# A change to a kernel

A Trainium2 kernel in Tile. Each change is traced through the code before it is run; then its result is given, and at the end why.

## The inputs

From the reference program:

~~~python
kernel_name = 'mk_cond_seq_d4_seqx_r4_11be6b'
~~~

The reference program's inputs, by name, type and shape:

~~~text
x: float32 [16, 256, 288]
cond_1152: float32 [16, 288]
L0_cond_P: float32 [288, 64]
L0_cond_W: float32 [2016, 288]
L0_cond_b: float32 [2016]
L1_cond_W_qkv: float32 [288, 864]
L1_cond_b_qkv: float32 [864]
L1_cond_W_proj: float32 [288, 288]
L1_cond_b_proj: float32 [288]
L1_cond_W_fc1: float32 [288, 1152]
L1_cond_b_fc1: float32 [1152]
L1_cond_W_fc2: float32 [1152, 288]
L1_cond_b_fc2: float32 [288]
L1_cond_W_ada: float32 [288, 1728]
L1_cond_b_ada: float32 [1728]
L2_cond_qkv_w: float32 [288, 864]
L2_cond_qkv_b: float32 [864]
L2_cond_out_w: float32 [288, 288]
L2_cond_out_b: float32 [288]
L2_cond_w1: float32 [288, 1152]
L2_cond_b1: float32 [1152]
L2_cond_w2: float32 [1152, 288]
L2_cond_b2: float32 [288]
L2_cond_ada_w: float32 [288, 1728]
L2_cond_ada_b: float32 [1728]
L3_cond_w_qkv: float32 [288, 864]
L3_cond_b_qkv: float32 [864]
L3_cond_w_proj: float32 [288, 288]
L3_cond_b_proj: float32 [288]
L3_cond_w_fc1: float32 [288, 1152]
L3_cond_b_fc1: float32 [1152]
L3_cond_w_fc2: float32 [1152, 288]
L3_cond_b_fc2: float32 [288]
L3_cond_w_ada: float32 [288, 1728]
L3_cond_b_ada: float32 [1728]
~~~

## The kernel

This version passes the check below. Parts that the changes do not touch are left out, as marked.

~~~python
# ... lines 1 to 3 stand in the diff
from concourse import mybir
from concourse.masks import make_identity
F32 = mybir.dt.float32
F32R = mybir.dt.float32r
BF16 = mybir.dt.bfloat16
F16 = mybir.dt.float16
AF = mybir.ActivationFunctionType
ALU = mybir.AluOpType
AX = mybir.AxisListType
PSUM = bass.MemoryType.PSUM
DRAM = bass.MemoryType.DRAM
C, T, H, HD, FF = 288, 256, 16, 18, 1152
P = 128
SM = 18 ** -0.5
NOSYNC = mybir.DependencyInfo(mybir.DependencyClass.NoSync, mybir.DependencyReason.DATA)
# ... lines 19 to 34 stand in the diff
        E = ctx.enter_context
        self.const = E(tc.tile_pool(name="const", bufs=1))
        self.wp = E(tc.tile_pool(name="wp", bufs=1))
        self.stp = E(tc.tile_pool(name="stp", bufs=2))
        self.xp = E(tc.tile_pool(name="xp", bufs=3))
        self.gp = E(tc.tile_pool(name="gp", bufs=2))
        self.xnp = E(tc.tile_pool(name="xnp", bufs=3))
        self.hp = E(tc.tile_pool(name="hp", bufs=3))
        self.qkp = E(tc.tile_pool(name="qkp", bufs=1))
        self.ep = E(tc.tile_pool(name="ep", bufs=4))
        self.glp = E(tc.tile_pool(name="glp", bufs=1))
# ... lines 46 to 53 stand in the diff
        nc, const = self.nc, self.const
        self.ident = const.tile([P, P], F32, name="ident")
        make_identity(nc, self.ident)
# ... lines 57 to 75 left out
        self.qs, self.ks, self.vv = [], [], []
        for i in range(4):
            q = const.tile([P, 4, T], F32R, name=f"qs{i}")
            k = const.tile([P, 4, T], F32R, name=f"ks{i}")
            v = const.tile([P, 2, H, 56], BF16, name=f"vv{i}") if i < self.NV else None
            self.qs.append(q)
            self.ks.append(k)
            if v is not None:
                self.vv.append(v)
        self.siT = const.tile([P, 3, 16], F32, name="siT")
        sh = [const.tile([P, 2, 5, 32], F32R, name=f"shT{i}") for i in range(2)]
        self.shT = [sh[i % 2] for i in range(self.NL)]
        self.scT = [const.tile([P, 2, 3, 16], F32, name=f"scT{i}") for i in range(self.NL)]
        self.xd = [self.dr.tile([self.NB * T, C], F32, name=f"xd{i}") for i in range(self.NL)]
        self.gd = [self.dr.tile([16, 2, C], F32, name=f"gd{i}") for i in range(self.NL)]
        self.qd = [self.dr.tile([2, 64, 16, T], F32, name=f"qd{i}") for i in range(2)]
    def ones(self):
        o = self.ep.tile([P, 2, T], F32, name="one1", tag="e32")
        i = self.nc.vector.memset(o, 1.0)
        if self.late:
            self.tc.add_manual_dep(i.ins, self.late, NOSYNC, reason="after what others wait for")
# ... lines 97 to 99 left out
        for v in self.vv:
            self.nc.vector.tensor_copy(v[:, :, :, 54:55], self.one.unsqueeze(2).unsqueeze(3).to_broadcast([P, 2, H, 1]))
    def silu(self, cond, Ws):
        self.Ws, nc = Ws, self.nc
        self.L = [dict() for _ in range(self.NL)]
        c = self.stage()[:16, 0:C]
        nc.sync.dma_start(c, cond)
# ... lines 107 to 113 stand in the diff
        nc.vector.tensor_copy(self.siT[0:32, 2, :], ps[0:32, 32:48])
        nc.vector.memset(self.siT[32:33, 2, :], 1.0)
    def stage(self):
        return self.stp.tile([P, 864], F32, name="st", tag="st")
    def split(self, hi, lo, src):
        self.nc.scalar.copy(hi, src)
        self.nc.vector.tensor_sub(lo, src, hi)
    def split_w(self, l, hi, lo, src):
        self.nc.scalar.copy(hi, src)
# ... lines 123 to 138 stand in the diff
        for j in range(6):
            h, a = divmod(j, 3)
            cs = slice(j * C, j * C + C)
            st = self.stage().rearrange("p (k c) -> p k c", k=3)
# ... lines 143 to 154 stand in the diff
                continue
# ... lines 156 to 162 stand in the diff
                nc.vector.tensor_scalar(self.scT[l][:, h, 0:2], v[:, 0:2], 1.0, None, ALU.add)
                for r in rep:
                    nc.vector.tensor_scalar(self.scT[l][r, h, 2], v[0:32, 2], 1.0, None, ALU.add)
                continue
            s4 = self.shT[l][:, h, 0:4].rearrange("p (k a) (d b) -> p k a d b", a=2, d=2)
            s5 = self.shT[l][:, h, 4].rearrange("p (d b) -> p d b", d=2)
            v2, v3 = v[:, 0:2].unsqueeze(2).to_broadcast([P, 2, 2, 16]), v[0:32, 2:3].to_broadcast([32, 2, 16])
            nc.vector.tensor_copy(s4[:, :, 0], v2)
            nc.vector.tensor_sub(s4[:, :, 1], v2, s4[:, :, 0])
            for r in rep:
                nc.vector.tensor_copy(s5[r], v3)
            nc.vector.scalar_tensor_tensor(s5[rep[2]], v3, 1.0, s5[rep[2]], ALU.mult, ALU.subtract)
    def prep_in(self, l, h, w, c0, n, W, b, perm=0):
        nc = self.nc
        cs = slice(c0, c0 + n)
        st = self.stage()[:, 0:3 * n].rearrange("p (k c) -> p k c", k=3)
        nc.sync.dma_start(st[:, 0:2], W[0:256, cs].rearrange("(k p) c -> p k c", p=128))
        for r in range(3):
            nc.sync.dma_start(st[r * 32:r * 32 + 32, 2], W[256:288, cs])
        nc.sync.dma_start(st[96:128, 2], b[cs].unsqueeze(0).to_broadcast([32, n]))
        if perm:
            st = st.rearrange("p k (r a d) -> p k d a r", a=2, d=HD)
            j = c0 // C
            parts = [(w[:, :, o:o + 16 * m].rearrange("p k (d a r) -> p k d a r", a=2, r=8), st[:, :, d:d + m], slice(o, o + 16 * m), slice(16 * d, 16 * d + 16 * m))
                     for o, d, m in ((256 * j, 0, 16), (512 + 32 * j, 16, 2))]
        else:
            parts = [(w[:, :, cs], st, cs, slice(0, n))]
        for wv, sv, _, _ in parts:
            for k in range(2):
# ... lines 192 to 211 stand in the diff
            yield from f(0)
    def weights(self, l, name, shape):
        w = self.L[l].get(name)
        if w is None:
            w = self.L[l][name] = self.L[l - 1][name] if l else self.wp.tile(shape, F32R, name=name, tag=name)
        return w
    def prep_q(self, l):
        wq = self.weights(l, "wq", [P, 5, 3 * C])
        for j in range(2):
            yield from self.prep_in(l, 0, wq, j * C, C, self.Ws[l]["qkv"], self.Ws[l]["b_qkv"], 1)
    def prep_v(self, l):
        wq = self.weights(l, "wq", [P, 5, 3 * C])
        yield from self.prep_in(l, 0, wq, 2 * C, C, self.Ws[l]["qkv"], self.Ws[l]["b_qkv"])
    def prep_o(self, l):
        nc, W = self.nc, self.Ws[l]
        wo = self.weights(l, "wo", [P, 5, C])
        st = self.stage()
        nc.sync.dma_start(st[:, 0:576].rearrange("p (k c) -> p k c", k=2), W["proj"][0:256].rearrange("(k p) c -> p k c", p=128))
        for r in range(3):
            nc.sync.dma_start(st[r * 32:r * 32 + 32, 576:864], W["proj"][256:288])
        nc.sync.dma_start(st[96:128, 576:864], W["b_proj"].unsqueeze(0).to_broadcast([32, C]))
        s3 = st.rearrange("p (k c) -> p k c", k=3)
        w4 = wo[:, 0:4, :].rearrange("p (k a) c -> p k a c", a=2)
        self.split_w(l, w4[:, :, 0], w4[:, :, 1], s3[:, 0:2])
# ... lines 236 to 242 stand in the diff
            yield from self.prep_in(l, 1, w1, 256 * j, 256 if j < 4 else 128, self.Ws[l]["fc1"], self.Ws[l]["b_fc1"])
    def prep_2(self, l):
        nc, W = self.nc, self.Ws[l]
        w2 = self.weights(l, "w2", [P, 2, 9, C])
        w2b = self.weights(l, "w2b", [P, C])
        for k in range(3):
            st = self.stage()
            s3 = st.rearrange("p (k c) -> p k c", k=3)
            nc.sync.dma_start(s3, W["fc2"][k * 384:k * 384 + 384].rearrange("(k p) c -> p k c", p=128))
            self.split_w(l, w2[:, 0, k * 3:k * 3 + 3], w2[:, 1, k * 3:k * 3 + 3], s3)
# ... lines 253 to 264 stand in the diff
                nc.tensor.transpose(p0v[:, k, t * 128:t * 128 + 128], src[:, t, k * 128:k * 128 + 128], self.ident)
        for t in range(2):
            nc.tensor.transpose(p1[:96, t * 128:t * 128 + 128], src[:, t, 256:352], self.ident)
        p1 = p1[:, 0:256]
        if scale is None:
            h4 = hT[:, 0:4].rearrange("p (k a) t -> p k a t", a=2)
            self.split(h4[:, :, 0], h4[:, :, 1], p0v)
            nc.scalar.copy(hT[0:96, 4], p1[0:96])
            nc.vector.scalar_tensor_tensor(hT[64:96, 4], p1[64:96], 1.0, hT[64:96, 4], ALU.mult, ALU.subtract)
        else:
            for k in range(2):
                s = scale[:, k, b:b + 1]
                nc.scalar.activation(hT[:, 2 * k], p0v[:, k], AF.Copy, scale=s)
                nc.vector.scalar_tensor_tensor(hT[:, 2 * k + 1], p0v[:, k], s, hT[:, 2 * k], ALU.mult, ALU.subtract)
            nc.scalar.activation(hT[0:96, 4], p1[0:96], AF.Copy, scale=scale[0:96, 2, b:b + 1])
            nc.vector.scalar_tensor_tensor(hT[64:96, 4], p1[64:96], scale[64:96, 2, b:b + 1], hT[64:96, 4], ALU.mult, ALU.subtract)
        nc.vector.tensor_copy(hT[96:128, 4], self.oh[96:128, b:b + 1].to_broadcast([32, T]))
    def layernorm(self, x):
# ... lines 283 to 292 left out
        xn = self.xnp.tile([P, 2, 352], F32, name="xn", tag="xn")
        nb = self.smp.tile([P, 2], F32, name="nb")
        nc.vector.scalar_tensor_tensor(nb, mv[:, :, 0], -1.0, rs, ALU.mult, ALU.mult)
        for t in range(2):
            nc.scalar.activation(xn[:, t, 0:288], x[:, t], AF.Identity, bias=nb[:, t:t + 1], scale=rs[:, t:t + 1])
        self.rep3(xn)
        return xn
    def rep3(self, xn):
        self.nc.vector.tensor_copy(xn[:, :, 288:352].rearrange("p t (r c) -> p t r c", r=2),
                                   xn[:, :, 256:288].unsqueeze(2).to_broadcast([P, 2, 2, 32]))
    def s1(self, g):
        nc, b, l = self.nc, g["b"], g["l"]
        x = g.get("xt")
        if x is None:
            x = self.xp.tile([P, 2, C], F32, name="x", tag="x", bufs=2)
            nc.sync.dma_start(x, self.xsrc(l)[b * T:b * T + T].rearrange("(t p) c -> p t c", p=128))
# ... lines 309 to 315 stand in the diff
        qk = [self.qkp.tile([P, 5, T], F32R, name=f"qk{i}", tag=f"qk{i}") for i in range(2)]
# ... lines 317 to 323 stand in the diff
                    nc.tensor.matmul(ps[:r, m * 256:m * 256 + 256], L["wq"][:, k, c0:c0 + r], hT[:, a], start=i == 0, stop=i == 6)
            psv = ps[:r, 0:mn * 256].rearrange("p (m t) -> p m t", m=mn)
            self.split(qk[0][:r, m0:m0 + mn], qk[1][:r, m0:m0 + mn], psv)
# ... lines 327 to 330 left out
    def store_rows(self, qd, hl, j, m0):
        v = qd[0:54].rearrange("(i d) x t -> i (d x) t", i=3)
        for i, src in enumerate(hl):
            at = ((slice(0, 3, 2), slice(1, 2)), (slice(0, 2), slice(2, 3)))[j][i]
            n = 2 - i
            if m0 < 4:
                dst = v[at, 0:256].rearrange("i (m p) t -> p i m t", p=128)
                src = src[:, m0:m0 + 2]
                for k in range(n):
                    self.nc.sync.dma_start(dst[:, k], src)
            else:
                for k in range(n):
                    self.nc.sync.dma_start(v[at, 256:288][k], src[32 * j:32 * j + 32, 4])
    def s1v(self, g):
# ... lines 345 to 351 stand in the diff
            r1 = self.tmp.tile([P, H, HD], F32, name="r1", tag="t1", bufs=4)
            nc.scalar.copy(vv[:, t, :, 0:18], pv)
            nc.vector.tensor_sub(r1, pv, vv[:, t, :, 0:18])
            nc.scalar.copy(vv[:, t, :, 18:36], r1)
            nc.gpsimd.tensor_sub(vv[:, t, :, 36:54], r1, vv[:, t, :, 18:36])
            yield
    def stacks(self, g, half):
        j = (g["i"] % 2) * 2 + half
        return self.qs[j], self.ks[j]
    def load_stacks(self, g):
        v = self.qd[g["i"] % 2].rearrange("j r (a hf p) t -> j a hf r (p t)", a=2, hf=2)
        for half in range(2):
            for par in range(2):
                for j, dst in enumerate(self.stacks(g, half)):
                    self.nc.sync.dma_start(dst.bitcast(F32)[64 * par:64 * par + 64].rearrange("r p t -> r (p t)"), v[j, par, half])
            yield
    def s2(self, g):
        nc = self.nc
        for p in range(8):
# ... lines 371 to 384 stand in the diff
                for par in range(2):
                    nc.sync.dma_start(qs.bitcast(F32)[64 * par + 54:64 * par + 55].rearrange("o p (q t) -> o (p q) t", q=2), nm[8 * par:8 * par + 8].bitcast(F32))
# ... lines 387 to 417 stand in the diff
                pf = po.rearrange("p q h c -> p (q h) c")
                nc.vector.tensor_reduce(s.rearrange("p q h d -> p (q h) d"), pf[:, :, 0:54].rearrange("p h (a d) -> p h d a", a=3), AX.X, ALU.add)
                nc.vector.reciprocal(rc, po[:, :, :, 54])
                ov = o[:, :, (p // 2) * 72:(p // 2) * 72 + 72].rearrange("p q (h d) -> p q h d", h=4)
                nc.gpsimd.tensor_mul(ov, s, rc.unsqueeze(3).to_broadcast([P, 2, 4, HD]))
            if p == 7:
                self.rep3(o)
# ... lines 425 to 431 stand in the diff
        nc.vector.tensor_mul(d, ps, gt)
        (nc.gpsimd if e in self.POOL_ADD else nc.vector).tensor_add(g["x"][:, t], g["x"][:, t], d)
    def gate(self, g, h):
        gt = self.gp.tile([P, C], F32, name="gt", tag="gt")
        self.nc.sync.dma_start(gt, self.gd[g["l"]][g["b"], h].unsqueeze(0).to_broadcast([P, C]))
        return gt
    def s4(self, g):
        b = g["b"]
        x = g["x"] = self.xp.tile([P, 2, C], F32, name="xr", tag="xr", bufs=2)
# ... lines 441 to 447 stand in the diff
            yield
    def s5a(self, g):
        L = self.L[g["l"]]
# ... lines 451 to 464 stand in the diff
                    nc.tensor.matmul(ps[:, m * 256:m * 256 + 256], L["w1"][:, k, c0:c0 + 128], hT[:, a], start=i == 0, stop=i == 6)
            psv = ps[:, 0:mn * 256].rearrange("p (m t) -> p m t", m=mn)
# ... lines 467 to 471 left out
    def s6(self, g):
        nc, b = self.nc, g["b"]
        gh, gl, L = g["gh"], g["gl"], self.L[g["l"]]
        gt = self.gate(g, 1)
        for t in range(2):
            s = slice(t * 128, t * 128 + 128)
            mm = [(self.ohr[96:128, b:b + 1].to_broadcast([32, 128]), L["w2b"][96:128])]
            for k in range(9):
                mm += [(gh[:, k, s], L["w2"][:, 0, k]), (gh[:, k, s], L["w2"][:, 1, k]), (gl[:, k, s], L["w2"][:, 0, k])]
# ... lines 481 to 484 left out
    def act(self, kind, g, ins):
        if kind != self.run_kind:
            self.run_kind, self.run_prev, self.run_cur = kind, self.run_cur, []
        if self.run_prev:
            self.tc.add_manual_dep(ins.ins, self.run_prev[-1].ins.name, NOSYNC, reason="table runs")
# ... lines 490 to 497 stand in the diff
        return self.out if l == self.NL - 1 else self.xd[l + 1]
    def run(self, out):
        self.out = out
        gs = []
        for l in range(self.NL):
            for b in range(self.NB):
# ... lines 504 to 556 stand in the diff
class Stream:
    def __init__(self, fn, n, lead, sub, gs):
        self.fn, self.n, self.lead, self.sub, self.gs = fn, n, lead, sub, gs
    def start(self, first):
        self.p = (first + self.lead) * self.n + self.sub
    def done(self):
        return self.p >= self.n * len(self.gs)
    def step(self):
        i, k = divmod(self.p, self.n)
        self.p += 1
        if not 0 <= i < len(self.gs):
            return None
        g = self.gs[i]
        if k == 0:
            self.gen = self.fn(g)
        r = next(self.gen, 0)
        self.k = k
        if k == self.n - 1:
            assert next(self.gen, 0) == 0
        return g
class Kern(Net):
    NSQ = 6
    LAG = 7
    def l0_setup(self, ctx, x, P_, Wp, bp):
        self.x_in, self.P_, self.Wp, self.bp = x, P_, Wp, bp
        self.UT = self.const.tile([P, C], F32, name="UT")
# ... lines 583 to 589 stand in the diff
        up = self.xp.tile([P, 8, 64], F32, name="up", tag="x", bufs=2)
        vd = self.dr.tile([16, 2048], F32, name="vd")
        sp = self.xnp.tile([P, 5, 16], F32R, name="sp", tag="xn")
        si2 = self.gp.tile([P, 16], F32, name="si2", tag="gt")
        s4 = sp[:, 0:4].rearrange("p (k a) b -> p k a b", a=2)
        nc.scalar.copy(s4[:, :, 0], self.siT[:, 0:2])
        nc.vector.tensor_sub(s4[:, :, 1], self.siT[:, 0:2], s4[:, :, 0])
# ... lines 597 to 601 left out
        sk = self.xnp.tile([P, 2, 64], F32, name="sk", tag="xn")
# ... lines 603 to 613 left out
        def spread(dst, src):
            for par in range(2):
                for o, c, h in ((0, 0, 0), (0, 32, 1), (32, 32, 0)):
# ... lines 617 to 623 stand in the diff
            for hf in range(2):
                ch = slice(hf * 1024, hf * 1024 + 1024)
# ... lines 626 to 630 left out
            for j in range(4):
                c = slice(j * 512, j * 512 + 512)
                pj = ps[j][0:16]
                if k < 2:
                    nc.scalar.copy(ws[:, 0, c], w[:, c])
                    (nc.vector if j == 3 else nc.gpsimd).tensor_sub(ws[:, 1, c], w[:, c], ws[:, 0, c])
                    for i, (x, y) in enumerate(((0, 0), (1, 0), (0, 1))):
                        nc.tensor.matmul(pj, sp[:, 2 * k + x], ws[:, y, c], start=k + i == 0, stop=False)
                else:
                    nc.scalar.copy(ws[0:96, 0, c], w[0:96, c])
                    (nc.vector if j % 2 else nc.gpsimd).tensor_sub(ws[32:64, 0, c], w[32:64, c], ws[32:64, 0, c])
                    nc.tensor.matmul(pj, sp[0:96, 4], ws[0:96, 0, c], start=False, stop=True)
# ... lines 643 to 648 left out
        spread(up, lambda par, h: vd[:, h * 1024:h * 1024 + 1024].rearrange("(r a) (i j) -> a i r j", a=2, i=32)[par])
# ... lines 650 to 652 left out
        for hf in range(2):
            pt = self.pp(hf)
            for r in range(4):
                nc.tensor.transpose(pt[:64, r * 128:r * 128 + 128], up[:, hf * 4 + r, :], self.ident)
            pv = pt[0:64].rearrange("p (r a i) -> p r a i", r=4, a=2)
            for par in range(2):
                s = slice(64 * par, 64 * par + 64)
                nc.vector.tensor_sub(A[s, hf * 4:hf * 4 + 4], up[s, hf * 4:hf * 4 + 4], pv[:, :, par])
        self.A = A
    def expm(self):
# ... lines 663 to 665 left out
        yield from self.skew()
        self.skewed = True
        A = self.A
        big = lambda: self.hp.tile([P, 8, 2, 64], F32, name="s", tag="hT")
# ... lines 670 to 675 left out
        def blocks(bd, src, h):
            for par in range(2):
                r = slice(64 * par, 64 * par + 64)
                nc.scalar.copy(bd[r, h, 64 * par:64 * par + 64], src[r])
        def prod(bd, rhs, w, use):
            last = None
            for i, h in enumerate(halves):
                ps = self.pp(i)
                for k in range(4):
                    nc.tensor.matmul(ps[:, k * w:k * w + w], bd[:, h.start + k], rhs[:, h.start + k], start=True, stop=True)
                    yield
                    if k == 1 and last:
                        use(*last)
                last = h, ps[:, 0:4 * w].rearrange("p (i w) -> p i w", i=4)
            use(*last)
# ... lines 691 to 693 left out
        for h in halves:
            nc.scalar.mul(x[:, h], A[:, h], 2.0 ** -n)
            blocks(bds[0], x[:, h], h)
        def use(h, ps):
            nc.scalar.mul(y[:, h], ps, -1.0)
            blocks(bds[1], y[:, h], h)
        yield from prod(bds[0], x, 64, use)
        def use(h, ps):
# ... lines 702 to 706 left out
        yield from prod(bds[1], y, 64, use)
        def use(h, ps):
            stt(asc[0][:, h], ps[:, :, 0:64], 6 / 5040, asc[0][:, h])
            stt(asc[1][:, h], ps[:, :, 64:128], 24 / 40320, asc[1][:, h])
        yield from prod(bds[2], bsc.rearrange("p r a j -> p r (a j)"), 128, use)
        def use(h, ps):
            stt(s[:, h, 0], ps, -1 / 6, x[:, h])
            blocks(bds[2], s[:, h, 0], h)
        yield from prod(bds[0], asc[0], 64, use)
        yield from prod(bds[1], asc[1], 64, lambda h, ps: stt(s[:, h, 1], ps, 1 / 12, y[:, h]))
        for k in range(n):
            t = big()
            def use(h, ps):
# ... lines 720 to 724 left out
            yield from prod(bds[(k + 1) % 2 if k else 2], s.rearrange("p r a j -> p r (a j)"), 128, use)
            s = t
        nc.vector.scalar_tensor_tensor(self.ET, s[:, :, 0], -(2.0 ** n), s[:, :, 1], ALU.mult, ALU.add)
    def qr(self):
        nc = self.nc
        LAG, BL = self.LAG, 4
        qb = self.xp.tile([P, 7, 64], F32, name="qb", tag="xr", bufs=2)
# ... lines 732 to 738 stand in the diff
        i64 = self.ident[0:64, 0:64]
        nc.vector.tensor_copy(S[:, 0], g[:64, 0:64])
        nc.vector.tensor_copy(S[:, 1], i64)
        qt = [self.tmp.tile([64, C], F32, name=f"qt{i}", tag="t1", bufs=4) for i in range(4)]
        ri, sg = qt[0][:, 0:64], qt[1][:, 0:64]
        rs, scr, sn = qt[2][:, 0:128].rearrange("p (a j) -> p a j", a=2), qt[2][:, 128:192], qt[2][:, 192:256]
        rq, sq = rs[:, 0], rs[:, 1]
        Tt = qt[3][:, 0:64]
        qc = self.xp.tile([64, 2, 64], F32, name="qc", tag="xr", bufs=2)
        msk, Wm = qc[:, 0], qc[:, 1]
# ... lines 749 to 755 stand in the diff
        nc.scalar.copy(Tt, ps[:64, 0:64])
        c2 = self.smp.tile([64, 2, BL], F32, name="c2", bufs=1)
        nc.vector.memset(c2[:, 0], 0.5)
        nc.vector.memset(c2[:, 1], -0.5)
        u = [self.smp.tile([64, 1], F32, name=f"u{i}", bufs=1) for i in range(6)]
        Sf = S.rearrange("p a j -> p (a j)")
# ... lines 762 to 782 left out
        def elim(j):
# ... lines 784 to 789 left out
            stt(Sf[:, j + 1:j + 65], b[:64, 1:65], u[1], Sf[:, j + 1:j + 65], ALU.mult, ALU.add)
            if j % BL == BL - 1:
# ... lines 792 to 798 stand in the diff
                for f in both:
                    next(f)
            yield
        kd = self.smp.tile([64, 1], F32, name="kd", bufs=1)
        nc.vector.tensor_mul(scr, sg, rq)
# ... lines 804 to 818 stand in the diff
        self.late = nc.vector.tensor_copy(self.U[0:32, 2], w[0:32, 128:192]).ins.name
    def s0(self, g):
        if g["l"]:
            return
        nc, b = self.nc, g["b"]
        par = b % 2
# ... lines 825 to 837 stand in the diff
                nc.tensor.transpose(p0v[:, k, t * 128:t * 128 + 128], xt[:, t, k * 128:k * 128 + 128], self.ident)
            nc.tensor.transpose(p1[:32, t * 128:t * 128 + 128], xt[:, t, 256:288], self.ident)
        xT = self.xnp.tile([P, 2, 352], F32, name="xT", tag="xn")
        xT1 = self.tmp.tile([32, T], F32, name="xT1", tag="t1", bufs=4)
# ... lines 842 to 848 stand in the diff
        zT = self.tmp.tile([64, T], F32, name="zT", tag="t1", bufs=4)
# ... lines 850 to 856 stand in the diff
                nc.sync.dma_start(self.xd[0][b * T:b * T + T].rearrange("(t p) c -> p t c", p=128), xt)
            yield
    PLAN = "00221112111101110010202222222220222222212122222222222222222032222122122322222222", "00110000000101101111111111111111111111011310111111111311211111113111111111111111"
    MAN = (0, 1)
    def before(self):
        a, b, c = self.q, self.expm(), self.prep()
        E = mybir.EngineType
        with self.tc.manual_schedule(engines={(E.PE, E.DVE, E.Activation, E.Pool)[i] for i in self.MAN}) if self.MAN else self.tc.high_priority(0):
            for m, n in zip(*self.PLAN):
                with self.tc.high_priority():
                    next(a, 0)
                for g, r in ((b, m), (c, n)):
                    for _ in range(int(r)):
                        next(g, 0)
            for g in (a, b, c):
                drain(g)
    def whole(self, ctx, cond, x, P_, Wp, bp, Ws, out):
        self.l0_setup(ctx, x, P_, Wp, bp)
        self.q = self.qr()
        next(self.q)
# ... lines 877 to 885 left out
def kernel(**inputs):
    from contextlib import ExitStack
    import numpy as np
    import concourse.bacc as bacc
    from concourse.bass_utils import run_bass_kernel_spmd
# ... lines 891 to 897 left out
    B = x.shape[0]
    give("x", x.reshape(B * T, C))
    give("cond", np.asarray(inputs["cond_1152"]))
    give("P", np.asarray(inputs["L0_cond_P"]))
    W, b = np.asarray(inputs["L0_cond_W"]), np.asarray(inputs["L0_cond_b"])
# ... lines 903 to 905 left out
    Wp, bp = np.zeros((C, 2048), W.dtype), np.zeros(2048, b.dtype)
    Wp[:, at], bp[at] = W.T, b
# ... lines 908 to 914 left out
    out = nc.dram_tensor("out_0_dram", (B * T, C), F32, kind="ExternalOutput").ap()
    with tile.TileContext(nc, schedule_with_timeline_sim=True) as tc:
        with ExitStack() as ctx:
            net = Kern(ctx, tc, B, len(Ws))
            net.whole(ctx, args["cond"], args["x"], args["P"], args["Wp"], args["bp"], Ws, out)
    r = run_bass_kernel_spmd(nc, [arrays], core_ids=[0])
    return np.asarray(r.results[0]["out_0_dram"]).reshape(B, T, C)
~~~

## The check

Each version is built for the chip and then run in the instruction-level simulator with its race detector on. The run must end, and the outputs must be finite and agree with the reference within bounds. A version can fail by a data race, a semaphore race, a deadlock, NaN or inf, wrong values, a read of memory that it has not written, or a refusal by the build. The simulator fills memory that was never written with NaN and refuses most reads of bytes that still belong to an earlier tile. Tile gives a tile its slot at its first write; tiles of one tag take their slots in the order in which the code first writes them, while other ready work may be reordered; a deadlock over slots is found when the kernel is built. The race detector takes semaphore waits and drains, with what follows from them, as order. Queue order serves between TensorE's matmuls and transposes, except in the row-tile case below; on another engine it does not order a compute instruction's write after an earlier compute instruction's read, whatever the distance. It also counts as data races, when nothing orders them, two engines on one PSUM bank and 32-partition quadrant, reads included; two matmuls from different row tiles of one tiling mode into one bank and quadrant; and two Pool instructions in which different Q7 cores both read or both write the same 16 partitions, the cores being counted from each operand's start partition. A wait on an engine's compute instruction covers its earlier compute instructions. Most reads of SBUF or PSUM bytes last written under another tensor's name are refused, padding included.

## Change 1, to the kernel above

~~~diff
--- before.py
+++ after.py
@@ -1,3 +1,4 @@
+from contextlib import ExitStack
 from itertools import chain
 import concourse.bass as bass
 import concourse.tile as tile
@@ -19,16 +20,16 @@
 class Net:
     NV = 3
     late = None
-    ORDER = "G Q Z D B Q A O Q Z O B A O V Z B A P V B Z N L B F B Z A P A L A F B B N A G G A G G"
-    LEAD = dict(P=(3, 0), Q=(2, 0), V=(1, 1), L=(1, 1), A=(1, 0), B=(0, 0), O=(-1, 0), N=(-1, 0), G=(-2, 4), F=(-2, 0), Z=(4, 0))
-    ORDER0, S0 = "D Q G Z B Q O Q Z B A O B V V A P L O B B A Z F Z P B L N Z A B B F N A A G G A A G G", 12
-    BANKS = dict(a=2, b=2, o=2, g=2)
-    BANK = dict(Qt="g", Ot="g", Nt="o", Q="g", V="g", A="a", M="a", B="b", W="g", F="g", G="g", Zf="g", Zt="g", Zz="g", Zd="g", prep="a")
-    BANK0 = dict(Qt="g", Ot="g", Nt="o", Q="g", V="g", A="a", M="a", B="b", W="a", F="g", G="g", Zf="g", Zt="g", Zz="g", Zd="a", prep="a")
+    ORDER = ("S A O Q Z Z  S A W O Q  S A W O Q V Z  S A W F Z L  S A W V N P  S A W F Z"
+             "  S A W N D  S A W D L  G P G W G G G")
+    LEAD = dict(P=(3, 0), Q=(2, 0), V=(2, 0), L=(2, 0), A=(1, 0), S=(0, 0), W=(0, 0), O=(-1, 0), N=(-1, 0), G=(-1, 0), F=(-2, 0), Z=(4, 0))
+    BANKS0 = dict(a=2, b=2, o=2, g=2)
+    BANKS = dict(b=2, o=2, g=4)
     DVE_LO = (1, 5, 10, 12)
     POOL_ADD = (0, 2, 3)
     GROUP = False
-    RATE, RATE0, DN = 1, 1, 3
+    RATE = 1
+    MANUAL = ("PE",)
     def __init__(self, ctx, tc, NB, NL):
         self.tc, self.nc, self.NB, self.NL = tc, tc.nc, NB, NL
         nc = self.nc
@@ -46,8 +47,9 @@
         self.smp = E(tc.tile_pool(name="smp", bufs=2))
         self.tmp = E(tc.tile_pool(name="tmp", bufs=2))
         self.dr = E(tc.tile_pool(name="dr", bufs=1, space=DRAM))
-        self.ps = {k: E(tc.tile_pool(name=f"ps_{k}", bufs=n, space=PSUM)) for k, n in self.BANKS.items()}
-        self.bk = self.BANK
+        self.pctx = ExitStack()
+        self.ps = {k: self.pctx.enter_context(tc.tile_pool(name=f"ps_{k}", bufs=n, space=PSUM)) for k, n in self.BANKS0.items()}
+        self.E = E
         self.run_kind, self.run_prev, self.run_cur = None, [], []
         self.consts()
     def consts(self):
@@ -107,7 +109,7 @@
         s = self.stage()[:16, 0:C]
         nc.scalar.activation(s, c, AF.Sigmoid)
         nc.vector.tensor_mul(s, s, c)
-        ps = self.bank("Q")
+        ps = self.bank()
         for k, (o, n) in enumerate(((0, 128), (128, 128), (256, 32))):
             nc.tensor.transpose(ps[:n, k * 16:k * 16 + 16], s[:, o:o + n], self.ident[:16, :16])
         nc.vector.tensor_copy(self.siT[:, 0:2, :], ps[:, 0:32].rearrange("p (k b) -> p k b", k=2))
@@ -123,16 +125,13 @@
         self.sub_w(l, lo, src, hi)
     def sub_w(self, l, lo, src, hi):
         (self.nc.vector if l else self.nc.gpsimd).tensor_sub(lo, src, hi)
-    def bank(self, use, k=None):
-        k = k or self.bk[use]
+    def bank(self, k="g"):
         return self.ps[k].tile([P, 512], F32, name=k, tag=k)
-    def spare(self, l):
-        return self.bank("prep") if l else self.bank(None, "b")
     def bias_rows(self, dst, src):
         o = src.start_partition()
         self.nc.scalar.activation(dst, src, AF.Copy, scale=self.msgn[o:o + 32])
-        yield
         self.nc.vector.scalar_tensor_tensor(dst, src, self.m2[o:o + 32], dst, ALU.mult, ALU.add)
+    DELAY = 6
     def prep_ada(self, l):
         nc, W = self.nc, self.Ws[l]
         i16 = self.ident[:16, :16]
@@ -143,12 +142,15 @@
             nc.sync.dma_start(st[:, 0:2], W["ada"][0:256, cs].rearrange("(k p) c -> p k c", p=128))
             nc.sync.dma_start(st[0:32, 2], W["ada"][256:288, cs])
             nc.sync.dma_start(st[32:33, 2], W["b_ada"][cs].unsqueeze(0))
-            ps = self.spare(l)
+            for _ in range(self.DELAY if l else 0):
+                yield
+            ps = self.bank() if l else self.bank("b")
             if a == 2:
                 for c in (slice(0, 144), slice(144, 288)):
                     for k, n in enumerate((128, 128, 33)):
                         nc.tensor.matmul(ps[:16, c], self.siT[:n, k, :], st[:n, k, c], start=k == 0, stop=k == 2)
-                        yield
+                        if not l:
+                            yield
                 ad = self.smp.tile([16, C], F32, name="ad")
                 nc.scalar.copy(ad, ps[:16, 0:C])
                 nc.sync.dma_start(self.gd[l][:, h, :], ad)
@@ -156,7 +158,8 @@
             for i, (o, m) in enumerate(((0, 128), (128, 128), (256, 32))):
                 for k, n in enumerate((128, 128, 33)):
                     nc.tensor.matmul(ps[:m, i * 16:i * 16 + 16], st[:n, k, o:o + m], self.siT[:n, k, :], start=k == 0, stop=k == 2)
-                    yield
+                    if not l:
+                        yield
             v = ps[:, 0:48].rearrange("p (k b) -> p k b", k=3)
             rep = [slice(32 * r, 32 * r + 32) for r in range(3)]
             if a == 1:
@@ -192,20 +195,19 @@
                 self.split_w(l, wv[:, 2 * k], wv[:, 2 * k + 1], sv[:, k])
             nc.scalar.copy(wv[0:96, 4], sv[0:96, 2])
             self.sub_w(l, wv[32:64, 4], sv[32:64, 2], wv[32:64, 4])
-        yield
-        ps = self.spare(l)[0:32, 0:n]
+        for _ in range(self.DELAY if self.ps.get("a") is None else 1):
+            yield
+        ps = (self.bank() if self.ps.get("a") is None else self.bank("b"))[0:32, 0:n]
         for _, _, ws, pc in parts:
             for i, (a, k) in enumerate(self.KW):
                 r = 96 if k == 4 else 128
                 nc.tensor.matmul(ps[:, pc], self.shT[l][:r, h, a], w[:r, k, ws], start=i == 0, stop=i == 6)
-                if i % 2:
+                if i % 2 and "a" in self.ps:
                     yield
         pv = ps.rearrange("p (d a r) -> p d a r", a=2, d=HD) if perm else ps
-        yield
         nc.vector.tensor_add(pv, pv, st[96:128, 2])
-        yield
         for _, _, ws, pc in parts:
-            yield from self.bias_rows(w[96:128, 4, ws], ps[:, pc])
+            self.bias_rows(w[96:128, 4, ws], ps[:, pc])
         yield
     def prep(self):
         for f in (self.prep_ada, self.prep_q, self.prep_v):
@@ -236,7 +238,8 @@
         yield
         nc.scalar.copy(wo[0:96, 4], s3[0:96, 2])
         self.sub_w(l, wo[32:64, 4], s3[32:64, 2], wo[32:64, 4])
-        yield from self.bias_rows(wo[96:128, 4], s3[96:128, 2])
+        self.bias_rows(wo[96:128, 4], s3[96:128, 2])
+        yield
     def prep_1(self, l, js=range(5)):
         w1 = self.weights(l, "w1", [P, 5, FF])
         for j in js:
@@ -253,12 +256,13 @@
             yield
         st = self.stage()
         nc.sync.dma_start(st[96:128, 0:C], W["b_fc2"].unsqueeze(0).to_broadcast([32, C]))
-        yield from self.bias_rows(w2b[96:128], st[96:128, 0:C])
+        self.bias_rows(w2b[96:128], st[96:128, 0:C])
+        yield
     KW = ((0, 0), (0, 1), (1, 0), (2, 2), (2, 3), (3, 2), (4, 4))
-    def transposed(self, use, src, hT, scale=None, b=0):
-        nc = self.nc
-        p0 = self.bank(use)
-        p1 = self.bank(use)
+    def transposed(self, src, hT, scale=None, b=0):
+        nc = self.nc
+        p0 = self.bank()
+        p1 = self.bank()
         p0v = p0.rearrange("p (k t) -> p k t", k=2)
         for k in range(2):
             for t in range(2):
@@ -309,7 +313,7 @@
         xn = self.layernorm(x)
         yield
         hT = g["hq"] = self.hp.tile([P, 5, T], F32R, name="hT", tag="hT")
-        self.transposed("Qt", xn, hT, self.scT[l][:, 0], b)
+        self.transposed(xn, hT, self.scT[l][:, 0], b)
         yield
     def s1q(self, g):
         nc, L, hT = self.nc, self.L[g["l"]], g["hq"]
@@ -317,7 +321,7 @@
         qd = self.qd[g["i"] % 2]
         for m0, mn in ((0, 2), (2, 2), (4, 1)):
             r = 128 if m0 < 4 else 64
-            ps = self.bank("Q")
+            ps = self.bank()
             for m in range(mn):
                 c0 = 128 * (m0 + m)
                 for i, (a, k) in enumerate(self.KW):
@@ -345,7 +349,7 @@
         nc, L, hT = self.nc, self.L[g["l"]], g["hq"]
         vv = self.vv[g["i"] % self.NV]
         for t in range(2):
-            ps = self.bank("V")[:, 0:C]
+            ps = self.bank()[:, 0:C]
             for i, (a, k) in enumerate(self.KW):
                 nc.tensor.matmul(ps, hT[:, a, t * 128:t * 128 + 128], L["wq"][:, k, 576:864], start=i == 0, stop=i == 6)
             pv = ps.rearrange("p (h d) -> p h d", h=H)
@@ -371,14 +375,15 @@
             qs, ks = self.stacks(g, p // 4)
             if p % 4 == 0:
                 mx = self.smp.tile([P, 2, 4, 2], F32, name="mx")
-            for par in range(2):
-                ps = self.bank("A")
-                r = 64 * par
-                for qt in range(2):
+            both = [self.bank() for _ in range(2)]
+            for qt in range(2):
+                for par, ps in enumerate(both):
+                    r = 64 * par
                     nc.tensor.matmul(ps[:, qt * 256:qt * 256 + 256], qs[r:r + 54, p % 4, qt * 128:qt * 128 + 128], ks[r:r + 54, p % 4, :], start=True, stop=True)
+            for par, ps in enumerate(both):
                 nc.vector.tensor_reduce(mx[:, par, p % 4, :], ps.rearrange("p (q k) -> p q k", q=2), AX.X, ALU.max)
             if p % 4 == 3:
-                pt = self.bank("M")
+                pt = self.bank()
                 nc.tensor.transpose(pt[:16, 0:128], mx.rearrange("p a b c -> p (a b c)"), self.ident)
                 nm = self.smp.tile([16, 128], F32R, name="nm")
                 nc.vector.tensor_scalar(nm, pt[:16, 0:128], -1.0, None, ALU.mult)
@@ -387,31 +392,35 @@
             yield
     def s3(self, g):
         nc = self.nc
-        vv = self.vv[g["i"] % self.NV]
-        o = g["o"] = self.xnp.tile([P, 2, 352], F32, name="o", tag="xn")
+        g["pv"] = {}
         for p in range(8):
             qs, ks = self.stacks(g, p // 4)
-            if p % 2 == 0:
-                po = self.bank(None, "o").rearrange("p (q h c) -> p q h c", q=2, h=4)
-            pv = []
-            for par in range(2):
-                r = 64 * par
+            pv = g["pv"][p] = []
+            both = [self.bank("b") for _ in range(2)]
+            for kt in range(2):
+                for par, ps in enumerate(both):
+                    r = 64 * par
+                    nc.tensor.matmul(ps[:, kt * 256:kt * 256 + 256], ks[r:r + 55, p % 4, kt * 128:kt * 128 + 128], qs[r:r + 55, p % 4, :], start=True, stop=True)
+            for par, ps in enumerate(both):
                 h = 2 * p + par
-                ps = self.bank("B")
-                for kt in range(2):
-                    nc.tensor.matmul(ps[:, kt * 256:kt * 256 + 256], ks[r:r + 55, p % 4, kt * 128:kt * 128 + 128], qs[r:r + 55, p % 4, :], start=True, stop=True)
                 e32 = self.ep.tile([P, 2, T], F32, name="e32")
                 self.act("exp", g, nc.scalar.activation(e32.rearrange("p k q -> p (k q)"), ps, AF.Exp, scale=SM))
                 ehi = e32.bitcast(BF16).rearrange("p k (q two) -> p k q two", two=2)[:, :, :, 1]
                 elo = self.ep.tile([P, 2, T], F16, name="elo")
                 (nc.vector if h in self.DVE_LO else nc.gpsimd).tensor_sub(elo, e32, ehi)
                 pv.append((h, ehi, elo))
-                if par or not self.GROUP:
-                    for h, ehi, elo in pv:
-                        for qt in range(2):
-                            for n, e in enumerate((ehi, ehi, elo, elo)):
-                                nc.tensor.matmul(po[:, qt, h % 4, 0:55], e[:, n % 2, qt * 128:qt * 128 + 128], vv[:, n % 2, h, 0:55], start=n == 0, stop=n == 3)
-                    pv = []
+            yield
+    def s3w(self, g):
+        nc = self.nc
+        vv = self.vv[g["i"] % self.NV]
+        o = g["o"] = self.xnp.tile([P, 2, 352], F32, name="o", tag="xn")
+        for p in range(8):
+            if p % 2 == 0:
+                po = self.bank("o").rearrange("p (q h c) -> p q h c", q=2, h=4)
+            for h, ehi, elo in g["pv"].pop(p):
+                for qt in range(2):
+                    for n, e in enumerate((ehi, ehi, elo, elo)):
+                        nc.tensor.matmul(po[:, qt, h % 4, 0:55], e[:, n % 2, qt * 128:qt * 128 + 128], vv[:, n % 2, h, 0:55], start=n == 0, stop=n == 3)
             if p % 2 == 1:
                 s = self.tmp.tile([P, 2, 4, HD], F32, name="osum", tag="t1", bufs=4)
                 rc = self.smp.tile([P, 2, 4], F32, name="rc")
@@ -425,7 +434,7 @@
             yield
     def out_gemm(self, g, gt, t, mm, e):
         nc = self.nc
-        ps = self.bank("WF"[e // 2])[:, 0:C]
+        ps = self.bank()[:, 0:C]
         for i, (a, w) in enumerate(mm):
             nc.tensor.matmul(ps, a, w, start=i == 0, stop=i == len(mm) - 1)
         d = self.tmp.tile([P, C], F32, name="dlt", tag="t1", bufs=4)
@@ -441,7 +450,7 @@
         self.nc.sync.dma_start(x, self.xsrc(g["l"])[b * T:b * T + T].rearrange("(t p) c -> p t c", p=128))
         gt = self.gate(g, 0)
         oT = self.hp.tile([P, 5, T], F32R, name="hT", tag="hT")
-        self.transposed("Ot", g["o"], oT, None, g["b"])
+        self.transposed(g["o"], oT, None, g["b"])
         yield
         for t in range(2):
             self.out_gemm(g, gt, t, [(oT[:, a, t * 128:t * 128 + 128], self.L[g["l"]]["wo"][:, k]) for a, k in self.KW], t)
@@ -451,14 +460,14 @@
         xn = self.layernorm(g["x"])
         yield
         hT = g["hT"] = self.hp.tile([P, 5, T], F32R, name="hT", tag="hT")
-        self.transposed("Nt", xn, hT, self.scT[g["l"]][:, 1], g["b"])
+        self.transposed(xn, hT, self.scT[g["l"]][:, 1], g["b"])
         yield
     def s5(self, g):
         nc, L, hT = self.nc, self.L[g["l"]], g["hT"]
         gh = g["gh"] = self.glp.tile([P, 9, T], F32R, name="gh")
         gl = g["gl"] = self.glp.tile([P, 9, T], F32R, name="gl")
         for m0, mn in ((0, 2), (2, 2), (4, 2), (6, 2), (8, 1)):
-            ps = self.bank("G")
+            ps = self.bank()
             for m in range(mn):
                 c0 = 128 * (m0 + m)
                 for i, (a, k) in enumerate(self.KW):
@@ -490,8 +499,6 @@
         self.run_cur.append(ins)
     def s0(self, g):
         return iter(())
-    def setup(self):
-        pass
     def xsrc(self, l):
         return self.xd[l]
     def xdst(self, l):
@@ -504,53 +511,50 @@
                 gs.append(dict(l=l, b=b, i=len(gs)))
         n = len(gs)
         G = self.G = lambda i: gs[i] if 0 <= i < n else None
-        def st(f, i):
-            g = G(i)
-            return f(g) if g is not None else iter(())
-        self.setup()
         self.ones()
-        streams = {k: Stream(f, n, lead, sub, gs) for k, (f, n, lead, sub) in dict(
-            P=(self.s1, 2, *self.LEAD["P"]), Q=(self.s1q, 3, *self.LEAD["Q"]), V=(self.s1v, 2, *self.LEAD["V"]),
-            L=(self.load_stacks, 2, *self.LEAD["L"]), A=(self.s2, 8, *self.LEAD["A"]), B=(self.s3, 8, *self.LEAD["B"]),
-            O=(self.s4, 3, *self.LEAD["O"]), N=(self.s5a, 2, *self.LEAD["N"]), G=(self.s5, 5, *self.LEAD["G"]),
-            F=(self.s6, 2, *self.LEAD["F"]), Z=(self.s0, 5, *self.LEAD["Z"])).items()}
+        self.pctx.close()
+        self.ps = {k: self.E(self.tc.tile_pool(name=f"ps_{k}2", bufs=n, space=PSUM)) for k, n in self.BANKS.items()}
+        streams = {k: Stream(f, n, *self.LEAD[k], gs) for k, (f, n) in dict(
+            P=(self.s1, 2), Q=(self.s1q, 3), V=(self.s1v, 2), L=(self.load_stacks, 2), A=(self.s2, 8), S=(self.s3, 8),
+            W=(self.s3w, 8), O=(self.s4, 3), N=(self.s5a, 2), G=(self.s5, 5), F=(self.s6, 2), Z=(self.s0, 5)).items()}
         first = -max(x.lead for x in streams.values()) - 1
         for x in streams.values():
             x.start(first)
-        orders = [o.split() for o in (self.ORDER0 or self.ORDER, self.ORDER)]
-        s = first
+        order = self.ORDER.split()
         late = {("O", 1): self.prep_o(0), **{("G", k): self.prep_1(0, (k,)) for k in range(5)}, ("F", 0): self.prep_2(0)}
         adas = chain.from_iterable(self.prep_ada(l) for l in range(1, self.NL))
-        while not all(x.done() for k, x in streams.items() if k != "Z"):
-            self.bk, order = (self.BANK0 or self.BANK, orders[0]) if s < self.S0 else (self.BANK, orders[1])
-            for tok in order:
-                if tok == "D":
-                    for _ in range(self.DN if s >= 0 else 0):
-                        next(adas, 0)
-                    continue
-                x = streams[tok]
-                drain(late.pop((tok, x.p % x.n), ()) if x.p >= 0 else ())
-                g = x.step()
-                for _ in range(self.RATE if s >= 0 else self.RATE0):
-                    k = next(iter(late), None)
-                    if k and next(late[k], 0) == 0:
-                        del late[k]
-                if g is None or g["b"] < self.NB - 1 or g["l"] + 1 == self.NL:
-                    continue
-                l, k = g["l"] + 1, x.k
-                if tok == "Q" and k == 2:
-                    if l == 1:
-                        drain(adas)
-                    late["Q", 0] = self.prep_q(l)
-                elif tok == "V" and k == 1:
-                    late["V", 0] = self.prep_v(l)
-                elif tok == "O" and k == 2:
-                    late["O", 1] = self.prep_o(l)
-                elif tok == "G":
-                    late["G", k] = self.prep_1(l, (k,))
-                elif tok == "F" and k == 1:
-                    late["F", 0] = self.prep_2(l)
-            s += 1
+        E = mybir.EngineType
+        with self.tc.manual_schedule(engines={getattr(E, e) for e in self.MANUAL}):
+            while not all(x.done() for k, x in streams.items() if k != "Z"):
+                for tok in order:
+                    self.part(streams, tok, late, adas)
+    def part(self, streams, tok, late, adas):
+        if tok == "D":
+            if not late:
+                next(adas, 0)
+            return
+        x = streams[tok]
+        drain(late.pop((tok, x.p % x.n), ()) if x.p >= 0 else ())
+        g = x.step()
+        for _ in range(self.RATE if x.p > 0 else 0):
+            k = next(iter(late), None)
+            if k and next(late[k], 0) == 0:
+                del late[k]
+        if g is None or g["b"] < self.NB - 1 or g["l"] + 1 == self.NL:
+            return
+        l, k = g["l"] + 1, x.k
+        if tok == "Q" and k == 2:
+            if l == 1:
+                drain(adas)
+            late["Q", 0] = self.prep_q(l)
+        elif tok == "V" and k == 1:
+            late["V", 0] = self.prep_v(l)
+        elif tok == "O" and k == 2:
+            late["O", 1] = self.prep_o(l)
+        elif tok == "G":
+            late["G", k] = self.prep_1(l, (k,))
+        elif tok == "F" and k == 1:
+            late["F", 0] = self.prep_2(l)
 def drain(gen):
     for _ in gen:
         pass
@@ -583,7 +587,7 @@
         self.U = self.const.tile([P, 3, 64], F32, name="U")
         self.ET = self.const.tile([P, 8, 64], F32, name="ET")
     def pp(self, i):
-        return self.bank(None, "a")
+        return self.bank("a")
     def skew(self):
         nc = self.nc
         A = self.xp.tile([P, 8, 64], F32, name="A", tag="x", bufs=2)
@@ -617,7 +621,7 @@
                     nc.sync.dma_start(dst[64 * par + o:64 * par + o + 32, :, c:c + 32], src(par, h))
         spread(bu, lambda par, h: self.bp[h * 1024:h * 1024 + 1024].rearrange("(i a j) -> i a j", a=1, j=32))
         nc.vector.tensor_mul(bu, bu, msk)
-        ps = [self.pp(0), self.pp(1), self.bank(None, "g"), self.bank(None, "o")]
+        ps = [self.pp(0), self.pp(1), self.bank(), self.bank("o")]
         for k in range(3):
             w = self.glp.tile([P, 2048], F32, name="wsk", tag=("gh", "gl")[k % 2])
             ws = self.wp.tile([P, 2, 2048], F32R, name="wss", tag=("w1", "w2")[k % 2])
@@ -732,7 +736,7 @@
         p3 = qb[:, 0:3]
         nc.sync.dma_start(p3[:, 0:2], self.P_[0:256].rearrange("(k p) c -> p k c", p=128))
         nc.sync.dma_start(p3[0:32, 2], self.P_[256:288])
-        g = self.bank(None, "o")
+        g = self.bank("o")
         for k, n in enumerate((128, 128, 32)):
             nc.tensor.matmul(g[:64, 0:64], p3[:n, k], p3[:n, k], start=k == 0, stop=k == 2)
         S = qb[0:64, 3:5]
@@ -749,7 +753,7 @@
         nc.gpsimd.memset(msk, -1.0)
         nc.gpsimd.affine_select(msk, msk, pattern=[[-1, 64]], compare_op=ALU.is_gt, fill=0.0, base=0, channel_multiplier=1)
         PT = self.gp.tile([64, C], F32, name="PT", tag="gt")
-        ps = self.bank(None, "g")
+        ps = self.bank()
         for k, n in enumerate((128, 128, 32)):
             nc.tensor.transpose(ps[:64, k * 128:k * 128 + n], p3[:n, k], self.ident[:n, :n])
         nc.scalar.copy(PT, ps[:64, 0:288])
@@ -792,7 +796,7 @@
                 norms(j)
             yield
         yield
-        a, b = self.bank(None, "g"), self.bank(None, "o")
+        a, b = self.bank(), self.bank("o")
         for i in range(64 + LAG):
             both = [f(j) for f, j in ((signs, i - LAG), (elim, i)) if 0 <= j < 64]
             for _ in range(4):
@@ -804,15 +808,15 @@
         nc.vector.tensor_mul(scr, scr, i64)
         nc.vector.tensor_reduce(kd, scr, AX.X, ALU.add)
         nc.vector.tensor_scalar(Wm, S[:, 1], kd, -2.0, ALU.mult, ALU.mult)
-        w = self.bank(None, "o")
+        w = self.bank("o")
         nc.tensor.transpose(w[:64, 0:64], Wm, i64)
         WT = qb[0:64, 5:7]
         for a in range(2):
             nc.vector.tensor_copy(WT[:, a], w[:64, 0:64])
-        w = self.bank(None, "o")
+        w = self.bank("o")
         nc.tensor.matmul(w[:, 0:288], WT.rearrange("p a c -> p (a c)"), PT, start=True, stop=True)
         nc.scalar.copy(self.UT, w[:, 0:288])
-        w = self.bank(None, "o")
+        w = self.bank("o")
         for k, n in enumerate((128, 128, 32)):
             nc.tensor.matmul(w[:n, k * 64:k * 64 + 64], PT[:, k * 128:k * 128 + n], WT[:, 0], start=True, stop=True)
         nc.vector.tensor_copy(self.U[:, 0:2], w[:, 0:128].rearrange("p (k c) -> p k c", k=2))
@@ -825,13 +829,13 @@
         r = slice(64 * par, 64 * par + 64)
         xt = g["xt"] = self.xp.tile([P, 2, C], F32, name="x", tag="x", bufs=2)
         nc.sync.dma_start(xt, self.x_in[b * T:b * T + T].rearrange("(t p) c -> p t c", p=128))
-        fp = self.bank("Zf")
+        fp = self.bank()
         nc.tensor.matmul(fp[:64, 0:C], self.ET[r, b // 2], self.UT[r], start=True, stop=True)
         F = self.tmp.tile([64, C], F32, name="Fb", tag="t1", bufs=4)
         nc.scalar.copy(F, fp[:64, 0:C])
         yield
-        p0 = self.bank("Zt")
-        p1 = self.bank("Zt")
+        p0 = self.bank()
+        p1 = self.bank()
         p0v = p0.rearrange("p (k t) -> p k t", k=2)
         for t in range(2):
             for k in range(2):
@@ -842,7 +846,7 @@
         nc.scalar.copy(xT[:, :, 0:T], p0v)
         nc.vector.tensor_copy(xT1, p1[:32, 0:T])
         yield
-        z = self.bank("Zz")
+        z = self.bank()
         for k in range(2):
             nc.tensor.matmul(z[:64, 0:T], self.U[:, k], xT[:, k, 0:T], start=k == 0, stop=False)
         nc.tensor.matmul(z[:64, 0:T], self.U[0:32, 2], xT1, start=False, stop=True)
@@ -850,7 +854,7 @@
         nc.scalar.copy(zT, z[:64, 0:T])
         yield
         for t in range(2):
-            d = self.bank("Zd")
+            d = self.bank()
             nc.tensor.matmul(d[:, 0:C], zT[:, t * 128:t * 128 + 128], F, start=True, stop=True)
             nc.vector.tensor_add(xt[:, t], xt[:, t], d[:, 0:C])
             if t == 1:
~~~

### Trace

1. Hunks in order.
- Imports: ExitStack at module level.
- Class constants: new ORDER and LEAD; BANKS0 a2 b2 o2 g2; BANKS b2 o2 g4; MANUAL PE.
- `__init__`: PSUM pools live in `self.pctx`.
- silu, `bank(k="g")`: the default tag is g; `spare` is gone.
- `bias_rows`: no longer a generator.
- prep_ada and prep_in: DELAY yields between the stage DMA and the matmuls, bank g or b.
- prep_o, prep_2: plain `bias_rows` calls.
- transposed, s1, s1q, s1v: all on g.
- s2: two banks, par innermost.
- s3 split into s3 (S, tag b, e32, elo) and s3w (W, tag o, xn).
- out_gemm, s4, s5a, s5: g.
- run/part: pools closed and reopened, one ORDER, PE in manual order.
- l0/qr/s0: bank names only.

2. Signatures. `bank(self, k="g")` takes one argument. The printed calls are `self.bank()`, `self.bank("b")`, `"o"` and `"a"`; `transposed(xn, hT, ...)` drops the use argument in s1, s4 and s5a. `bias_rows` has three callers, all changed from `yield from`. Calls in left-out lines cannot be seen. `setup` and `bk` have no printed user left.

3. PSUM space. BANKS0 is 2+2+2+2 = 8 banks and BANKS is 2+2+4 = 8, each tile `[P, 512]` F32, 2 KiB. Is an old tile used after `self.pctx.close()`? `qr`, `expm` and `prep` are ended by `drain(g)` in `before`, and the `adas` and `late` generators take banks only when first stepped, from the new `self.ps`. `self.ps.get("a") is None` then selects g.

4. Token counts. ORDER holds S 8, A 8, W 8, O 3, Q 3, Z 5, V 2, F 2, L 2, N 2, P 2, G 5. These equal the streams' n, so each trip advances every stream by one group. W comes first in segment 2, after two S: S0, S1 W0, S2 W1, ..., S7 W6, and W7 in the G segment. Both have lead (0,0), so `g["pv"]` is set at S0 before `g["pv"].pop(p)`.

5. Deadlock test. PE runs in code order and tiles of a tag are first written in code order. If every tile finds a free slot when the code is walked in order, the earliest waiting instruction can always go. So slots are counted in code order.
- e32 and elo, 4 each: after S(p+1), p and p+1 hold 4; W(p) frees 2 before S(p+2). Next trip, S0 finds 7 freed by W7.
- b, 2: S(p+1) needs exp(p), whose e32 slots W(p-2) freed earlier. The act edges only point to earlier instructions.
- o, 2: one `po` per even p, read at odd p.
- g, 4: s2 holds 2, frees them by the two reduces, then `pt`; transposed and Z hold 2. No g tile is held across a yield, since prep_in yields between matmuls only if `"a" in self.ps`, and prep_ada only if `not l`.

6. xn, 3 slots. The old `o` is last read by O step 0 in segment 1; xT is written by the second Z there and read by Z in segment 3. The new `o` is written at W p=1 in segment 3. In segment 5 N and P each add one: o, N's xn, P's xn, exactly 3. N's goes in segment 7, P's in the last. xT of the next trip finds room. The tightest count closes at 3.

7. hT, 3 slots: at O0 the live ones are P's hq (until V in segment 5) and oT; N's hT arrives in segment 7 and all five G read it in the last segment, where P adds one. At most 3. t1, 4: Fb (Z0 to Z4), xT1 (Z1 to Z2), zT (Z2 to Z4), plus one short dlt, osum or r1. x: 2, xr: 2; F of group s-2 in segment 6 frees xr before O of the following trip. gh, 1 slot: F reads in segments 4 and 6, G rewrites last.

8. Stage tiles, 2 slots, now held over six yields. Could three be held? `adas` steps only `if not late`, and holds one. Once the first `late` set is empty, new entries arise at Q k=2 of group 15, and `drain(adas)` runs before `late["Q", 0]` is set. After that, one suspended entry (the first key) plus one being drained gives two. No third holder exists.

9. Does a layer's data arrive before its reader? Group 16 has P at trip 13: step 1, last segment, reads scT[1]. Q of group 15, lead 2, drains `adas` at trip 13 in segment 3, earlier. prep_q for layer 1 is drained by Q step 0 at trip 14; prep_v starts after V k=1. Writing wq columns 0 to 575 then leaves V's 576 to 863 alone. In layer 0, `late` entries for w1 and w2 are drained before their first G and F. shT is shared by i % 2; with `drain(adas)` unchanged, NL's value decides, and its line is not printed; the drain comes at the same point in the stream (Q k=2 of group 15) as before.

10. Buffers by group index. V now has lead 2: at trip s, vv[(s+2)%3] is written while W reads vv[s%3]; distinct. hq of group s+2 was written by P at trip s-1, so V reads a live tile. L writes stacks of s+2, the parity S reads at trip s. L's first half is in segment 4, after S tokens p = 0..3; the second is in segment 8, after S7. So half 0 and half 1 are finished first in code, and Tile orders the rest. A works on the other parity.

11. s2 and s3 interleave row tiles: `both[0]` gets rows 0.., `both[1]` rows 64... May two row tiles meet in one bank? Each par has its own tile, hence its own bank. When a bank passes to the other row tile, the reduce or exp that read it lies between, and the new matmul waits on that reader, which itself waited on the old matmul. Each matmul starts and stops alone; the Trainium skill states that `first_mm` clears bits, not data, so the second half-bank leaves the first intact. po reads columns 0:55, all written.

12. `bias_rows`: activation then `scalar_tensor_tensor` on the same dst; the missing yield removes no wait, as Tile generates it. Operands are unchanged. Pool still touches no PSUM: `tensor_sub(elo, e32, ehi)` is all SBUF. In `before`, PLAN now meets fewer yields; leftovers are drained, and prep alone uses b and st.

13. Forecast. No fault is found. The riskiest new access is the S-before-W lag with exactly four e32 slots, together with three xn slots; "S A W" placing W(p) before S(p+2), and the last reads of the old `o` (segment 1) and of xT (segment 3) coming before N and P in segment 5, close them. The remaining doubt is the reopening of PSUM pools and the unseen lines. The version is expected to pass.

Verdict before the run: it passes the check (chance of passing: 80 in 100).

### Result

The version passed the check.

## Why change 1 passed

A near version produced NaN or inf:

~~~text
NonfiniteError: the PE array's copy of I-2719's weights has 693 nonfinite elements, 4.229736328125%
~~~

From that version to this one:

~~~diff
--- before.py
+++ after.py
@@ -21,6 +21,6 @@
     NV = 3
     late = None
-    ORDER = ("S A O Q Z Z  S A W O Q  S A W O Q V Z  S A W F Z L  S A W V N P  S A W F L Z"
-             "  S A W N D  S A W D  G P G W G G G")
+    ORDER = ("S A O Q Z Z  S A W O Q  S A W O Q V Z  S A W F Z L  S A W V N P  S A W F Z"
+             "  S A W N D  S A W D L  G P G W G G G")
     LEAD = dict(P=(3, 0), Q=(2, 0), V=(2, 0), L=(2, 0), A=(1, 0), S=(0, 0), W=(0, 0), O=(-1, 0), N=(-1, 0), G=(-1, 0), F=(-2, 0), Z=(4, 0))
     BANKS0 = dict(a=2, b=2, o=2, g=2)
~~~

The fragile place is the second `L` of a trip. `stacks` picks `j = (g["i"] % 2) * 2 + half`, and L has lead 2, so at trip s it refills the stacks that S (`s3`, lead 0) is reading. Half 1 is read at p = 4 to 7, since s3 takes `p // 4`. The ORDER line puts this `L` after `S A W D` in the eighth segment, behind S7; W reads the exp tiles and vv, not the stacks. The first `L`, in the fourth segment, follows S at p = 3.

The near version had `S A W F L Z` in segment six, ahead of S6 and S7. Tile keeps the code order of conflicting accesses, so no race arises: both steps read group s+2's rows. The load covers 64 rows for each `par` of a half, row 54 included, while s2 writes that row's negated maximum for group s+2 only from the next trip. Without a proper maximum the exponential therefore likely grew too large for a finite `e32` or for the F16 `elo`. The message fits the PV matmul: its stationary operand, `e[:, n % 2, ...]`, is 128 by 128, and 693 of 16384 is the printed 4.229736328125%. That the instruction belongs to this matmul is likely, not named. The rule comes from the code: `stacks` has two parities, and L's lead equals that depth.

On a chip. No chip run of this version is shown, and a pass in the simulator leaves that open.

The trace in hindsight. The forecast was right. Step 10 decided it: "the second is in segment 8, after S7", on "the parity S reads at trip s", is exactly the order that the near version broke. Step 13 ranked the e32 and xn slots as riskiest and did not name this order, though step 10 had closed it. The recount agrees: S, A and W eight times each, L twice, three xn, four e32. Steps 2 and 9 rest partly on left-out lines (other callers, the value of NL), and step 5 partly on calls of `act` in left-out lines. The result settles those doubts and the PSUM reopening for the checker.

To carry over. When a token order is rewritten over double-buffered stacks, compare each loader's lead with the buffer depth, and check that each half's load comes after the last reader of that half in the same trip. Automatic ordering keeps the written order of conflicting accesses even when it is the wrong one.
